# Re-pipelining of the post-attention group loop across the Pool, Activation, PE and Vector engines

A Trainium2 kernel in raw Bass, reviewed for correctness before it was run.

## The reference

~~~python
import numpy as np
import jax
import jax.numpy as jnp
def _softmax(x, axis=-1):
    return jax.nn.softmax(x, axis=axis)
def _gelu(x):
    return jax.nn.gelu(x, approximate=True)
def _silu(x):
    return jax.nn.silu(x)
def _sigmoid(x):
    return jax.nn.sigmoid(x)
def _layernorm(x, axis=-1, eps=1e-05):
    m = jnp.mean(x, axis=axis, keepdims=True)
    v = jnp.var(x, axis=axis, keepdims=True)
    return (x - m) / jnp.sqrt(v + eps)
def _scatter_add(tgt, idx, src, axis=0):
    return tgt.at[idx].add(src)
def _segment_sum(src, seg, n):
    return jax.ops.segment_sum(src, seg, n)
kernel_name = 'mk_sandwich_d1_jaxref_r8_dc7ed8'
def setup_inputs(seed: int=0):
    np.random.seed(seed)
    _w = jnp.asarray
    def _L0_attn_setup():
        import jax, jax.numpy as jnp
        import numpy as np
        B, S, HID = (4, 128, 128)
        H = 8
        HD = HID // H
        NQ = 8
        RATIO = 0.5
        FF = 4 * HID
        EPS_COS = 1e-08
        LN_EPS = 1e-05
        def _layernorm(x, g, b):
            m = jnp.mean(x, axis=-1, keepdims=True)
            v = jnp.var(x, axis=-1, keepdims=True)
            return (x - m) * jax.lax.rsqrt(v + LN_EPS) * g + b
        key = jax.random.key(seed)
        ks = jax.random.split(key, 24)
        sc = 0.02
        inp = {'x': jax.random.normal(ks[0], (B, S, HID), jnp.float32), 'Wq': jax.random.normal(ks[1], (H, HID, HD)) * sc, 'bq': jnp.zeros((H, HD)), 'Wk': jax.random.normal(ks[2], (H, HID, HD)) * sc, 'bk': jnp.zeros((H, HD)), 'Wv': jax.random.normal(ks[3], (H, HID, HD)) * sc, 'bv': jnp.zeros((H, HD)), 'Wc2q': jax.random.normal(ks[4], (H, HD, NQ)) * sc, 'bc2q': jnp.zeros((H, NQ)), 'Wo': jax.random.normal(ks[5], (HID, HID)) * sc, 'bo': jnp.zeros((HID,)), 'g1': jnp.ones((HID,)), 'beta1': jnp.zeros((HID,)), 'g2': jnp.ones((HID,)), 'beta2': jnp.zeros((HID,)), 'W1': jax.random.normal(ks[6], (HID, FF)) * sc, 'b1': jnp.zeros((FF,)), 'Wm': jax.random.normal(ks[7], (FF, NQ)) * sc, 'bm': jnp.zeros((NQ,)), 'Wqo': jax.random.normal(ks[8], (NQ, FF)) * sc, 'bqo': jnp.zeros((FF,)), 'W2': jax.random.normal(ks[9], (FF, HID)) * sc, 'b2': jnp.zeros((HID,))}
        return inp
    _L0_attn_in = _L0_attn_setup()
    def _L0_ffn_setup():
        import jax, jax.numpy as jnp
        import numpy as np
        NUM_EXPERTS = 8
        N_EMBD = 128
        D_FF = 4 * N_EMBD
        B, S = (4, 256)
        key = jax.random.key(seed)
        ks = jax.random.split(key, 6)
        x = jax.random.normal(ks[0], (B, S, N_EMBD), dtype=jnp.float32)
        gate_w = jax.random.normal(ks[1], (N_EMBD, NUM_EXPERTS), dtype=jnp.float32) * 0.02
        w1 = jax.random.normal(ks[2], (NUM_EXPERTS, N_EMBD, D_FF), dtype=jnp.float32) * 0.02
        b1 = jnp.zeros((NUM_EXPERTS, D_FF), dtype=jnp.float32)
        w2 = jax.random.normal(ks[3], (NUM_EXPERTS, D_FF, N_EMBD), dtype=jnp.float32) * 0.02
        b2 = jnp.zeros((NUM_EXPERTS, N_EMBD), dtype=jnp.float32)
        return {'x': x, 'gate_w': gate_w, 'w1': w1, 'b1': b1, 'w2': w2, 'b2': b2}
    _L0_ffn_in = _L0_ffn_setup()
    _d = {'L0_attn_x': _L0_attn_in['x'], 'L0_attn_Wq': _L0_attn_in['Wq'], 'L0_attn_bq': _L0_attn_in['bq'], 'L0_attn_Wk': _L0_attn_in['Wk'], 'L0_attn_bk': _L0_attn_in['bk'], 'L0_attn_Wv': _L0_attn_in['Wv'], 'L0_attn_bv': _L0_attn_in['bv'], 'L0_attn_Wc2q': _L0_attn_in['Wc2q'], 'L0_attn_bc2q': _L0_attn_in['bc2q'], 'L0_attn_Wo': _L0_attn_in['Wo'], 'L0_attn_bo': _L0_attn_in['bo'], 'L0_attn_g1': _L0_attn_in['g1'], 'L0_attn_beta1': _L0_attn_in['beta1'], 'L0_attn_g2': _L0_attn_in['g2'], 'L0_attn_beta2': _L0_attn_in['beta2'], 'L0_attn_W1': _L0_attn_in['W1'], 'L0_attn_b1': _L0_attn_in['b1'], 'L0_attn_Wm': _L0_attn_in['Wm'], 'L0_attn_bm': _L0_attn_in['bm'], 'L0_attn_Wqo': _L0_attn_in['Wqo'], 'L0_attn_bqo': _L0_attn_in['bqo'], 'L0_attn_W2': _L0_attn_in['W2'], 'L0_attn_b2': _L0_attn_in['b2'], 'L0_ffn_gate_w': _L0_ffn_in['gate_w'], 'L0_ffn_w1': _L0_ffn_in['w1'], 'L0_ffn_b1': _L0_ffn_in['b1'], 'L0_ffn_w2': _L0_ffn_in['w2'], 'L0_ffn_b2': _L0_ffn_in['b2']}
    _x0 = _d['L0_attn_x']
    _d['L0_attn_x'] = jax.random.normal(jax.random.fold_in(jax.random.key(seed), 1), (16, 256, 128), dtype=_x0.dtype)
    del _x0
    return _d
def reference(L0_attn_x, L0_attn_Wq, L0_attn_bq, L0_attn_Wk, L0_attn_bk, L0_attn_Wv, L0_attn_bv, L0_attn_Wc2q, L0_attn_bc2q, L0_attn_Wo, L0_attn_bo, L0_attn_g1, L0_attn_beta1, L0_attn_g2, L0_attn_beta2, L0_attn_W1, L0_attn_b1, L0_attn_Wm, L0_attn_bm, L0_attn_Wqo, L0_attn_bqo, L0_attn_W2, L0_attn_b2, L0_ffn_gate_w, L0_ffn_w1, L0_ffn_b1, L0_ffn_w2, L0_ffn_b2):
    def _L0_attn_ref(x, Wq, bq, Wk, bk, Wv, bv, Wc2q, bc2q, Wo, bo, g1, beta1, g2, beta2, W1, b1, Wm, bm, Wqo, bqo, W2, b2):
        import jax, jax.numpy as jnp
        import numpy as np
        B, S, HID = (4, 128, 128)
        H = 8
        HD = HID // H
        NQ = 8
        RATIO = 0.5
        FF = 4 * HID
        EPS_COS = 1e-08
        LN_EPS = 1e-05
        def _layernorm(x, g, b):
            m = jnp.mean(x, axis=-1, keepdims=True)
            v = jnp.var(x, axis=-1, keepdims=True)
            return (x - m) * jax.lax.rsqrt(v + LN_EPS) * g + b
        Q = jnp.einsum('bsh,nhd->bnsd', x, Wq) + bq[None, :, None, :]
        K = jnp.einsum('bsh,nhd->bnsd', x, Wk) + bk[None, :, None, :]
        V = jnp.einsum('bsh,nhd->bnsd', x, Wv) + bv[None, :, None, :]
        qq = jnp.einsum('bnsd,ndq->bnsq', Q, Wc2q) + bc2q[None, :, None, :]
        kq = jnp.einsum('bnsd,ndq->bnsq', K, Wc2q) + bc2q[None, :, None, :]
        qn = jnp.linalg.norm(qq, axis=-1)
        kn = jnp.linalg.norm(kq, axis=-1)
        dots = jnp.einsum('bnsq,bntq->bnst', qq, kq)
        fid = dots / jnp.maximum(qn[..., :, None] * kn[..., None, :], EPS_COS)
        qw = fid * (1.0 + 0.1 * jnp.sin(fid * jnp.pi))
        cw = jnp.einsum('bnsd,bntd->bnst', Q, K) / np.sqrt(HD).astype(np.float32)
        aw = RATIO * qw + (1.0 - RATIO) * cw
        probs = jax.nn.softmax(aw, axis=-1)
        heads = jnp.einsum('bnst,bntd->bnsd', probs, V)
        attn = heads.transpose(0, 2, 1, 3).reshape(x.shape[0], x.shape[1], HID)
        attn = attn @ Wo + bo
        x1 = _layernorm(x + attn, g1, beta1)
        h = x1 @ W1 + b1
        qm = h @ Wm + bm
        qe = jnp.tanh(qm) * jnp.cos(qm * (jnp.pi / 4))
        ha = qe @ Wqo + bqo
        ff = ha @ W2 + b2
        out = _layernorm(x1 + ff, g2, beta2)
        return out
    def _L0_ffn_ref(x, gate_w, w1, b1, w2, b2):
        import jax, jax.numpy as jnp
        import numpy as np
        NUM_EXPERTS = 8
        N_EMBD = 128
        D_FF = 4 * N_EMBD
        B, S = (4, 256)
        Bb, Ss, D = x.shape
        x_flat = x.reshape(-1, D)
        router_logits = x_flat @ gate_w
        router_probs = jax.nn.softmax(router_logits, axis=-1)
        expert_idx = jnp.argmax(router_probs, axis=-1)
        expert_w = jnp.take_along_axis(router_probs, expert_idx[:, None], axis=1)[:, 0]
        out = jnp.zeros_like(x_flat)
        for e in range(NUM_EXPERTS):
            h = jax.nn.gelu(x_flat @ w1[e] + b1[e], approximate=False)
            y = h @ w2[e] + b2[e]
            sel = expert_idx == e
            out = out + jnp.where(sel, expert_w, 0.0)[:, None] * y
        return out.reshape(Bb, Ss, D)
    x = L0_attn_x
    x = x + _layernorm(_L0_attn_ref(_layernorm(x, axis=-1), L0_attn_Wq, L0_attn_bq, L0_attn_Wk, L0_attn_bk, L0_attn_Wv, L0_attn_bv, L0_attn_Wc2q, L0_attn_bc2q, L0_attn_Wo, L0_attn_bo, L0_attn_g1, L0_attn_beta1, L0_attn_g2, L0_attn_beta2, L0_attn_W1, L0_attn_b1, L0_attn_Wm, L0_attn_bm, L0_attn_Wqo, L0_attn_bqo, L0_attn_W2, L0_attn_b2), axis=-1)
    x = x + _layernorm(_L0_ffn_ref(_layernorm(x, axis=-1), L0_ffn_gate_w, L0_ffn_w1, L0_ffn_b1, L0_ffn_w2, L0_ffn_b2), axis=-1)
    return x
_drawn_inputs = setup_inputs
def setup_inputs(seed=0):
    import zlib
    import numpy as np
    out = dict(_drawn_inputs(seed))
    spreads = {'L0_attn_bq': (0.0, 0.8),
     'L0_attn_bk': (0.0, 2.0),
     'L0_attn_bv': (0.0, 0.1),
     'L0_attn_bc2q': (0.0, 2.0),
     'L0_attn_bo': (0.0, 0.1),
     'L0_attn_g1': (1.0, 0.2),
     'L0_attn_beta1': (0.0, 0.1),
     'L0_attn_g2': (1.0, 0.2),
     'L0_attn_beta2': (0.0, 0.1),
     'L0_attn_b1': (0.0, 0.8),
     'L0_attn_bm': (0.0, 0.908),
     'L0_attn_bqo': (0.0, 0.1),
     'L0_attn_b2': (0.0, 0.1),
     'L0_ffn_b1': (0.0, 0.1),
     'L0_ffn_b2': (0.0, 0.1)}
    factors = {'L0_attn_Wq': 8.0,
     'L0_attn_Wk': 8.0,
     'L0_attn_Wv': 3.099,
     'L0_attn_Wc2q': 62.584,
     'L0_attn_W1': 4.124,
     'L0_attn_Wm': 3.587}
    for name, (base, spread) in spreads.items():
        noise = np.random.default_rng([zlib.crc32(name.encode()), seed]).standard_normal(out[name].shape)
        drawn = base * np.exp(spread * noise) if base else spread * noise
        out[name] = jnp.asarray(drawn.astype(out[name].dtype))
    for name, factor in factors.items():
        out[name] = (out[name] * factor).astype(out[name].dtype)
    return out
~~~

## The kernel before

This version passed the check below.

Parts that the change does not touch are left out, as marked.

~~~python
from contextlib import ExitStack
import concourse.bass as bass
from concourse import mybir
F32 = mybir.dt.float32
BF16 = mybir.dt.bfloat16
FP16 = mybir.dt.float16
I32 = mybir.dt.int32
ALU = mybir.AluOpType
ACT = mybir.ActivationFunctionType
AX_X = mybir.AxisListType.X
AX_XY = mybir.AxisListType.XY
RMAX = bass.bass_isa.ReduceOp.max
P = 128
PI = 3.141592653589793
LN_EPS = 1e-05
EPS_COS = 1e-08
MAGIC = 1.5 * 2.0 ** 23
def bass_sandwich(
    nc: bass.Bass,
    x_d: bass.AP, Wq: bass.AP, bq: bass.AP, Wk: bass.AP, bk: bass.AP, Wv: bass.AP, bv: bass.AP,
    Wc2q: bass.AP, bc2q: bass.AP, Wo: bass.AP, bo: bass.AP, g1: bass.AP, beta1: bass.AP,
    g2: bass.AP, beta2: bass.AP, W1: bass.AP, b1: bass.AP, Wm: bass.AP, bm: bass.AP,
# ... lines 23 to 25 left out
):
    NB, S, C = x_d.shape
    H, _, HD = Wq.shape
    NQ = Wc2q.shape[2]
    FF = W1.shape[1]
    NE, _, EF = ew1.shape
    assert C == P and H * HD == P and S == 2 * P and FF == 4 * P and EF == 4 * P
    TPB = S // P
    NT = NB * TPB
    GT = 4
    NG = NT // GT
    HW = NQ + HD
    SIDE = H * HW
    PW = 2 * SIDE + H * HD
    FC = FF // P
    EC = EF // P
    HP = H // 2
    UW = 2 * TPB * S
    VW = HD + 1
    KC = 6 * HD
    QBLK = 4 * NQ
    TS = 256
    RS = TS // P
    NS = NT * P // TS + NE
    ROW = 2 * C + 2
    assert PW == 512 and UW == 1024 and QBLK == 32
    ctx = ExitStack()
    with ctx:
        def sb(name, shape, dt=F32):
            return ctx.enter_context(nc.sbuf_tensor(name, shape, dt))
        def sem(name):
            return ctx.enter_context(nc.semaphore(name))
        ps = ctx.enter_context(nc.psum_tensor("ps", [P, 8, 512], F32))
# ... lines 59 to 101 left out
        xs_d = nc.dram_tensor("sorted_rows", [NS * TS, ROW], F32).ap()
# ... lines 103 to 135 left out
        DEPTH = 6
        def cut_up(flat, off, n, shape, depth):
            bufs = [flat[:, off + i * n:off + (i + 1) * n] for i in range(depth)]
            return bufs if shape is None else [v.rearrange("p (a n) -> p a n", a=shape) for v in bufs]
# ... lines 140 to 158 left out
        W_C = H * S
        OPW = 3 * W_C + 2 * S
# ... lines 161 to 172 left out
        W = [big[:, i, :, :] for i in range(2)]
# ... lines 174 to 277 left out
        T_BY = ["act", "dve", "act", "dve", "act", "act", "act"]
# ... lines 279 to 306 left out
        def _(sp):
# ... lines 308 to 315 left out
            sp.dma_start(wm_sb[:, :, :], Wm.rearrange("(c p) n -> p c n", p=P)).then_inc(post_loaded, 16)
            sp.dma_start(b1c[:, :], b1.rearrange("(c p) -> p c", p=P), allow_slow_non_contiguous=True).then_inc(post_loaded, 16)
            sp.dma_start(bm_row[:, :], bm.rearrange("(a n) -> a n", a=1)).then_inc(post_loaded, 16)
            sp.dma_start(wqo9[0:NQ, :], Wqo).then_inc(post_loaded, 16)
            sp.dma_start(wqo9[NQ:NQ + 1, :], bqo.rearrange("(a n) -> a n", a=1)).then_inc(post_loaded, 16)
            sp.dma_start(w2_sb[:, :, :], W2.rearrange("(c p) n -> p c n", p=P)).then_inc(post_loaded, 16)
            sp.dma_start(b2_row[:, :], b2.rearrange("(a n) -> a n", a=1)).then_inc(post_loaded, 16)
            sp.dma_start(wo_sb[:, :], Wo).then_inc(post_loaded, 16)
            for i, v in enumerate((bo, g1, beta1, g2, beta2)):
                sp.dma_start(vec_bc[:, i, :], v.partition_broadcast(P)).then_inc(post_loaded, 16)
            sp.dma_start(gw_sb[:, :], gate_w).then_inc(post_loaded, 16)
            sp.dma_start(eb1_sb[:, :, :], eb1.rearrange("e (c p) -> p e c", p=P), allow_slow_non_contiguous=True).then_inc(post_loaded, 16)
            sp.dma_start(eb2_sb[:, :], eb2.rearrange("e p -> p e"), allow_slow_non_contiguous=True).then_inc(post_loaded, 16)
            sp.wait_ge(zfill, 1)
            zc = NS * TS * ROW // P // 4
# ... lines 331 to 334 left out
            def tile_in(i, j):
                s = DEPTH * i + j
                e = sp.value_load(exp_i[0:1, s:s + 1] if isinstance(s, int) else exp_i[0:1, bass.ds(s, 1)],
                                  min_val=0, max_val=NE - 1)
                if exists(i - 1, j):
# ... lines 340 to 357 left out
        def _(pool):
# ... lines 359 to 372 left out
            nc.gpsimd.memset(e9[:, :], 0.0).then_inc(consts_ready, 1)
            nc.gpsimd.memset(qe[:, :, :], 1.0).then_inc(consts_ready, 1)
            nc.gpsimd.memset(ones[:, :], 1.0).then_inc(consts_ready, 1)
            pool.wait_ge(consts_ready, 14)
# ... lines 377 to 379 left out
            nc.gpsimd.iota(pref[:, :], pattern=[[-1, NE]], base=NE, channel_multiplier=0,
                           allow_small_or_imprecise_dtypes=True).then_inc(consts_ready, 1)
            nc.gpsimd.iota(tile_no[:, :], pattern=[[1, NS]], base=0, channel_multiplier=0,
                           allow_small_or_imprecise_dtypes=True).then_inc(consts_ready, 1)
            nc.gpsimd.iota(tok_id[:, :], pattern=[[P, NT]], base=1, channel_multiplier=1,
                           allow_small_or_imprecise_dtypes=True).then_inc(consts_ready, 1)
            def pool_rstd(g):
                pool.wait_ge(st_var, g + 1)
# ... lines 388 to 407 left out
            def prep_batch(b, slow):
# ... lines 409 to 415 left out
                for s, dst in ((0, cq_tok), (1, ck_tok)):
                    src = qk_view(t0, s, NQ, HW)
                    if not (isinstance(b, int) and b == 0):
                        pool.wait_ge(t_ps, (b - 1) * 7 + 2 + 2 * s)
                    a, c, e = (dst[:, :, :, o, :] for o in (1, 0, 2))
# ... lines 421 to 424 left out
                    pool.wait_ge(prep, b * 5 + 1 + s)
                if isinstance(b, int) and b == 0:
                    pool.wait_ge(inv_ready, 1)
                for s in (1, 0):
                    src = qk_view(t0, s, 0, NQ)
                    if not (isinstance(b, int) and b == 0):
                        pool.wait_ge(t_ps, (b - 1) * 7 + (6 if s else 7))
                    by = inv[:, bass.ds(t0, TPB), s * H:(s + 1) * H].unsqueeze(3).to_broadcast([P, TPB, H, NQ])
# ... lines 433 to 439 left out
                    else:
                        for tt in range(TPB):
                            for g in range(2):
                                flat = uk_tok[:, tt, 4 * g:4 * g + 4, :].rearrange("p h n -> p (h n)")
                                hi = diag_view(flat, 0)
                                lo = diag_view(flat, 2 * NQ)
                                u = scr_u[:, tt, 4 * g:4 * g + 4, :]
                                ub = u.unsqueeze(2).to_broadcast([P, 4, 2, NQ])
                                chained(nc.gpsimd.tensor_copy(hi, ub))
                                last = nc.gpsimd.tensor_tensor(lo, ub, hi, ALU.subtract)
                                if tt == TPB - 1 and g == 1:
                                    last.then_inc(prep, 1)
                                    pool.wait_ge(prep, b * 5 + 3)
                                else:
                                    chained(last)
                return t0
            def diag_view(flat, off):
                v = flat[:, off:off + 1]
                ap = [list(d) for d in v.ap]
                return bass.AP(v.tensor, v.offset, [ap[0], [P + QBLK, 4], [NQ, 2], [1, NQ]])
            PREP_STEPS = 3 + 3 + 1 + 4 + 3 + 2
            def prep_v(b, par):
                if not (isinstance(b, int) and b < 2):
                    pool.wait_ge(pv_done, b)
                v = vbuf[:, par, :, 0:H * VW].rearrange("p t (h n) -> p t h n", h=H)[:, :, :, 0:HD]
# ... lines 465 to 471 left out
            def rstd_c(k, name, n):
# ... lines 473 to 476 left out
                nc.gpsimd.tensor_tensor(ln[:, k, :, 9], ln[:, k, :, 8], mhalf[:, 0:GT], ALU.pow).then_inc(step["r_" + name], 1)
            def xnb(g):
                if not (isinstance(g, int) and g == 0):
                    pool.wait_ge(step["y"], g)
                nc.gpsimd.tensor_copy(xnb4, x_all[:, bass.ds(g * GT, GT), :]).then_inc(step["nb"], 1)
                pool.wait_ge(step["nb"], 2 * g + 1)
                apart(pool)
                for i in range(GT):
                    ts = nc.gpsimd.tensor_scalar(xnb4[:, i, :], xnb4[:, i, :], xstat[:, 0, i:i + 1], xstat[:, 1, i:i + 1],
                                                 ALU.subtract, ALU.mult)
                ts.then_inc(step["nb"], 1)
                pool.wait_ge(step["nb"], 2 * g + 2)
                nc.gpsimd.tensor_tensor(xnb4, xnb4, bo_bc.unsqueeze(1).to_broadcast([P, GT, C]), ALU.add).then_inc(step["xnb"], 1)
            def xstats(g):
                nc.gpsimd.tensor_copy(xstat[:, :, :], mv_all[:, :, bass.ds(g * GT, GT)]).then_inc(step["na"], 1)
                pool.wait_ge(step["na"], g + 1)
            def c_body(g, one_, two, more):
                if one_:
                    rstd_c(0, "a", g)
                if two:
                    rstd_c(1, "b", g - 1)
                if more:
                    xstats(g + 1)
                    xnb(g + 1)
                if two:
                    rstd_c(2, "c", g - 1)
                    rstd_c(3, "d", g - 1)
                    pool.wait_ge(step["xr"], g)
                    nc.gpsimd.tensor_copy(proj[:, bass.ds((g - 1) * GT, GT), 0:C], xr4)
                    nc.gpsimd.tensor_copy(proj[:, bass.ds((g - 1) * GT, GT), 2 * C + 1], tok_id[:, bass.ds((g - 1) * GT, GT)]).then_inc(step["rows"], 1)
            xstats(0)
            xnb(0)
            c_loop(pool, c_body)
            pool.wait_ge(rsem["i"], 1)
            pool.wait_ge(step["rows"], NG + 1)
            pool.wait_ge(z_stored, 64)
            for t in range(NT):
                nc.gpsimd.indirect_dma_start(xs_d, bass.IndirectOffsetOnAxis(ap=sl_i[:, t:t + 1], axis=0),
                                             proj[:, t, 0:ROW], None).then_inc(scat, 16)
            out2 = out.rearrange("b s c -> (b s) c")
            def f_rstd(i, j):
                s = DEPTH * i + j
                par = j % 2
                pool.wait_ge(fs["var"], s + 1)
                apart(pool)
                nc.gpsimd.tensor_scalar(fst[:, par, :, 8], fst[:, par, :, 7], LN_EPS, None, ALU.add).then_inc(fs["veps"], 1)
                pool.wait_ge(fs["veps"], s + 1)
                nc.gpsimd.tensor_tensor(fst[:, par, :, 9], fst[:, par, :, 8], mhalf[:, 0:RS], ALU.pow).then_inc(fs["r"], 1)
            def f_store(i, j):
                s = DEPTH * i + j
                pool.wait_ge(fs["idx"], s + 1)
                pool.wait_ge(fs["res"], s + 1)
# ... lines 529 to 541 left out
        def _(act):
# ... lines 543 to 550 left out
            act.wait_ge(set_pe, 1)
            nc.scalar.copy(wT[:, :, :].rearrange("p a n -> p (a n)"), ps[:, 4, 0:2 * P]).then_inc(set_cp, 1)
            with act.Fori(0, NG) as g:
                act.wait_ge(xnT_ps, g + 2)
                act.wait_ge(proj_ps, g * GT + 1)
                nc.scalar.copy(gb[:, 1, :, :].rearrange("p t n -> p (t n)"), tbank).then_inc(xnT_ready, 1)
            act.wait_ge(nrm, 1)
            n2f = n2[:, :, :].rearrange("p t h -> p (t h)")
            nc.scalar.activation(inv[:, :, :].rearrange("p t h -> p (t h)"), n2f, ACT.Sqrt).then_inc(nrm_root, 1)
            def body(b, par, first, last, slow):
                def sin(n):
# ... lines 562 to 564 left out
                    else:
                        act.wait_ge(unit_ready, 3 * HP * b + HP + n + 1)
                        src = slot[(HP + n) % 3]
                    if n == 0 and not (isinstance(b, int) and b < 2):
                        act.wait_ge(pv_done, b)
                    nc.scalar.activation(W[par][:, n, :], src, ACT.Sin, scale=PI * (1 - 1e-6)).then_inc(sin_ready, 1)
                def evac(n, b1, par1):
                    act.wait_ge(t_ps, 7 * b1 + n + 1)
                    dst, src = t_dst(par1, n)
                    nc.scalar.copy(dst, src).then_inc(t_act, 1)
                def nxt(n):
                    if not last:
                        evac(n, b + 1, 1 - par)
                if first:
# ... lines 579 to 586 left out
                for n in range(HP):
                    act.wait_ge(z_ready, HP * b + n + 1)
                    nc.scalar.activation(W[par][:, n, :], W[par][:, n, :], ACT.Exp).then_inc(p_ready, 1)
                    if n == 0 and not first:
                        act.wait_ge(pv_done, b + 1)
                        act.wait_ge(h_tr, b)
                        nc.scalar.copy(hT[:, :], hbank).then_inc(h_sb, 1)
                    if n in (1, 2):
                        nxt(2 * n)
                if last:
                    act.wait_ge(pv_done, b + 2)
                    act.wait_ge(h_tr, b + 1)
                    nc.scalar.copy(hT[:, :], hbank).then_inc(h_sb, 1)
            act.wait_ge(z_stored, 64)
            either(act, body)
            def flat(v):
                return v.rearrange("p t n -> p (t n)")
            def copy_at(g):
                if not (isinstance(g, int) and g == 0):
                    act.wait_ge(step["at_ps"], g)
                nc.scalar.copy(at4, proj[:, bass.ds(g * GT, GT), 0:C]).then_inc(step["at"], 1)
            def c_body(g, one_, two, more):
                if one_:
                    act.wait_ge(step["at_ps"], g + 1)
                    nc.scalar.copy(flat(aT4), ps[:, 0, :]).then_inc(step["aT"], 1)
                    if more:
                        copy_at(g + 1)
                    act.wait_ge(step["x1_ps"], g + 1)
                    nc.scalar.copy(flat(x1T4), ps[:, 2, :]).then_inc(step["x1T"], 1)
                    act.wait_ge(step["v0"], g + 1)
                    nc.scalar.activation(qm[:, 2, :, :], qm[:, 0, :, :], ACT.Tanh).then_inc(step["tanh"], 1)
                    act.wait_ge(step["ang"], g + 1)
                    nc.scalar.activation(qm[:, 3, :, :], qm[:, 1, :, :], ACT.Sin, bias=halfpi[:, 0:1], scale=-2 * PI).then_inc(step["cos"], 1)
                if two:
                    act.wait_ge(step["xr_ps"], g)
                    nc.scalar.copy(flat(xrT4), ps[:, 6, :]).then_inc(step["xrT"], 1)
                if one_:
                    act.wait_ge(step["qe_ps"], g + 1)
                    nc.scalar.copy(qeT[:, :], ps[0:NQ + 1, 4, :]).then_inc(step["qeT"], 1)
            act.wait_ge(h_done, NB + 1)
            copy_at(0)
            c_loop(act, c_body)
            act.wait_ge(rsem["e"], 1)
            nc.scalar.activation(rt[:, 1, :, :], rt[:, 1, :, :], ACT.Exp).then_inc(rsem["s"], 1)
            def f_xT(i, j):
                act.wait_ge(fs["xT_ps"], DEPTH * i + j + 1)
                nc.scalar.copy(fxT[j % 2], ps[:, 0, 0:TS]).then_inc(fs["xT"], 1)
            def f_body(i, j):
                s = DEPTH * i + j
                par = j % 2
                for c in range(EC):
                    if c % 2 == 0:
                        act.wait_ge(fs["h_ps"], s * (EC // 2) + c // 2 + 1)
                    bias = fbias[:, s, c:c + 1] if isinstance(s, int) else fbias[:, bass.ds(s, 1), c:c + 1].rearrange("p s c -> p (s c)")
                    nc.scalar.activation(fg[par][:, c, :], ps[:, 1 + 2 * par + c // 2, (c % 2) * TS:(c % 2 + 1) * TS], ACT.Gelu,
                                         bias=bias).then_inc(fs["g"], 1)
                if exists(*after(i, j, 2)):
                    f_xT(*after(i, j, 2))
                act.wait_ge(fs["y_ps"], s + 1)
                bias = fbias[:, s, EC:EC + 1] if isinstance(s, int) else fbias[:, bass.ds(s, 1), EC:EC + 1].rearrange("p s c -> p (s c)")
                nc.scalar.activation(fyT[par], ps[:, 5 + 2 * par, 0:TS], ACT.Identity, bias=bias).then_inc(fs["yT"], 1)
            f_xT(0, 0)
            f_xT(0, 1)
# ... lines 650 to 652 left out
        def _(pe):
# ... lines 654 to 665 left out
            for i in range(2):
                nc.tensor.matmul(ps[:, 5, i * w:(i + 1) * w], wT[:, i, :], bdiag[:, :], start=True, stop=True)
            for i in range(2):
                mm = nc.tensor.matmul(ps[:, 5, (2 + i) * w:(3 + i) * w], bcol_bc[:, i, :], bdiag[:, :], start=True, stop=True)
            mm.then_inc(set_pe, 1)
            with pe.Fori(0, NG) as g:
# ... lines 672 to 678 left out
                for i in range(GT):
                    pe.wait_ge(proj_ready, g * GT + i + 1)
                    nc.tensor.matmul(ps[:, i, :], gb[:, 1, i, :], wcat[:, :], start=True, stop=True).then_inc(proj_ps, 1)
            pe.wait_ge(post_loaded, 16 * 17)
            pe.wait_ge(consts_ready, 16)
# ... lines 684 to 693 left out
            for i in range(FC):
                nc.tensor.matmul(ps[:, 3, 0:NQ], b1c_bc[:, i, :], wm_sb[:, i, :], start=(i == 0), stop=False)
            nc.tensor.matmul(ps[:, 3, 0:NQ], one[:, :], bm_row[:, :], start=False, stop=True)
            for i in range(FC):
                nc.tensor.matmul(ps[0:NQ + 1, 4, 0:C], wqoT[:, i, :], w2_sb[:, i, :], start=(i == 0), stop=False)
            nc.tensor.matmul(ps[0:NQ + 1, 4, 0:C], e9[:, :], b2_row[:, :], start=False, stop=True).then_inc(set_pe, 1)
            pe.wait_ge(set_cp, 7)
            def body(b, par, first, last, slow):
                def scores(k):
                    if 3 <= k < 2 * HP + 3:
                        pe.wait_ge(unit_free, 2 * HP * b + k - 2)
                    elif k >= 2 * HP + 3:
                        pe.wait_ge(z_ready, HP * b + k - 2 * HP - 2)
                    elif not first:
                        pe.wait_ge(z_ready, HP * b + k - 2)
                    return slot[k % 3]
                def guard_unit(n):
                    pe.wait_ge(g_mask, HP * b + n + 1)
                    o = scores(HP + n + 1)
                    for h in range(2):
                        for kt in range(TPB):
                            c = (h * TPB + kt) * S
                            mm = nc.tensor.matmul(o[:, c:c + S], g_row[:, S + kt * P:S + (kt + 1) * P],
                                                  g_qrow[:, h * S:(h + 1) * S], start=True, stop=True)
                    mm.then_inc(g_ps, 1)
                    pe.wait_ge(g_min, HP * b + n + 1)
# ... lines 720 to 728 left out
                def max_unit(n):
                    o = scores(n)
                    for h in range(2):
                        for qt in range(TPB):
                            c = (h * TPB + qt) * S
                            mm = nc.tensor.matmul(o[:, c:c + S], cqT[par][0:KC, 2 * n + h, qt * P:(qt + 1) * P],
                                                  ckT[par][0:KC, 2 * n + h, :], start=True, stop=True)
                    mm.then_inc(unit_ready, 1)
                def cos_unit(n):
                    o = scores(HP + n)
                    for h in range(2):
                        for kt in range(TPB):
                            c = (h * TPB + kt) * S
                            mm = nc.tensor.matmul(o[:, c:c + S], ukT[par][:, 2 * n + h, kt * P:(kt + 1) * P],
                                                  uqT[par][:, n // 2, :], start=True, stop=True)
                    mm.then_inc(unit_ready, 1)
                    if slow:
                        guard_unit(n)
                def logit_unit(n):
                    o = scores(2 * HP + n)
                    for h in range(2):
                        for kt in range(TPB):
                            c = (h * TPB + kt) * S
                            mm = nc.tensor.matmul(o[:, c:c + S], ckT[par][0:KC + 2, 2 * n + h, kt * P:(kt + 1) * P],
                                                  cqT[par][0:KC + 2, 2 * n + h, :], start=True, stop=True)
                    mm.then_inc(unit_ready, 1)
                def trans(n, b1):
                    pe.wait_ge(prep, b1 * 5 + [1, 1, 2, 2, 3, 3, 4][n])
                    bank_free(b1, n)
                    if n == 0 and not (isinstance(b1, int) and b1 == 0):
                        pe.wait_ge(m_T, 2 * b1)
                    for tt in range(TPB):
# ... lines 761 to 775 left out
                def bank_free(b1, n):
                    a, d = act_before(b1, n), dve_before(b1, n)
                    if not (isinstance(a, int) and a == 0):
                        pe.wait_ge(t_act, a)
                    if not (isinstance(d, int) and d == 0):
                        pe.wait_ge(t_dve, d)
                def nxt(n):
                    if not last:
                        trans(n, b + 1)
                def maxima(r):
# ... lines 786 to 795 left out
                def pv(b1, par1, g):
# ... lines 797 to 800 left out
                    for kt in range(TPB):
                        for j in range(4):
                            h = 4 * g + j
                            c = ((h % 2) * TPB + kt) * S
                            mm = nc.tensor.matmul(hbank[32 * j:32 * j + 32, g * S:(g + 1) * S],
                                                  vbuf[:, par1, kt, h * VW:h * VW + 32],
                                                  W[par1][:, h // 2, c:c + S], start=(kt == 0), stop=(kt == 1),
                                                  skip_group_check=True)
                    if g == 1:
                        mm.then_inc(pv_done, 1)
# ... lines 811 to 837 left out
                cos_unit(2)
                if not slow:
                    maxima(0)
                    maxima(1)
                if not first:
                    pv(b - 1, 1 - par, 0)
                cos_unit(3)
# ... lines 845 to 848 left out
                logit_unit(1)
                if not first:
                    pv(b - 1, 1 - par, 1)
                nxt(2)
                logit_unit(2)
                if not first:
                    heads_back(b - 1)
                nxt(3)
                logit_unit(3)
                nxt(4)
                if last:
                    pv(b, par, 0)
                    pv(b, par, 1)
                    heads_back(b)
            either(pe, body)
            def turned(bank, src, n=GT):
                for i in range(n):
                    mm = nc.tensor.transpose(bank[:, i * P:(i + 1) * P], src[:, i, :], ident[:, :])
                return mm
            def c_body(g, one_, two, more):
                if one_:
                    pe.wait_ge(step["at"], g + 1)
                    turned(ps[:, 0, :], at4).then_inc(step["at_ps"], 1)
                    pe.wait_ge(step["aT"], g + 1)
                    for i in range(GT):
                        mm = nc.tensor.matmul(ps[:, 1, i * P:(i + 1) * P], aT4[:, i, :], wo_sb[:, :], start=True, stop=True)
                    mm.then_inc(step["wo_ps"], 1)
                if two:
                    pe.wait_ge(step["qeT"], g)
                    for i in range(GT):
                        mm = nc.tensor.matmul(ps[:, 5, i * P:(i + 1) * P], qeT[:, i * P:(i + 1) * P], wB[:, :], start=True, stop=True)
                    mm.then_inc(step["ff_ps"], 1)
                if one_:
                    pe.wait_ge(step["x1"], g + 1)
                    turned(ps[:, 2, :], x14).then_inc(step["x1_ps"], 1)
                    pe.wait_ge(step["x1T"], g + 1)
                    for i in range(GT):
                        mm = nc.tensor.matmul(ps[:, 3, i * NQ:(i + 1) * NQ], x1T4[:, i, :], wA[:, :], start=True, stop=True)
                    mm.then_inc(step["qm_ps"], 1)
                if two:
                    pe.wait_ge(step["xr"], g)
                    turned(ps[:, 6, :], xr4).then_inc(step["xr_ps"], 1)
                if one_:
                    pe.wait_ge(step["qe"], g + 1)
                    for i in range(GT):
                        mm = nc.tensor.transpose(ps[0:NQ + 1, 4, i * P:(i + 1) * P], qe[:, i, :], ident[:, :])
                    mm.then_inc(step["qe_ps"], 1)
                if two:
                    pe.wait_ge(step["xrT"], g)
                    for i in range(GT):
                        mm = nc.tensor.matmul(ps[:, 7, i * NE:(i + 1) * NE], xrT4[:, i, :], gw_sb[:, :], start=True, stop=True)
                    mm.then_inc(step["lg_ps"], 1)
            pe.wait_ge(h_done, NB + 1)
            c_loop(pe, c_body)
            pe.wait_ge(rsem["p"], 1)
            m = rt[:, 0, :, :].rearrange("p t e -> p (t e)")
            nc.tensor.matmul(ps[:, 0, 0:NT * NE], tri[:, :], m, start=True, stop=True)
            nc.tensor.matmul(ps[:, 1, 0:NT * NE], ones[:, :], m, start=True, stop=True).then_inc(rsem["p"], 1)
            def f_in(i, j):
                s = DEPTH * i + j
                pe.wait_ge(f_rows[j], 16 * (i + 1))
                if exists(*after(i, j, -1)):
                    pe.wait_ge(fs["xT"], s)
                for t in range(RS):
                    mm = nc.tensor.transpose(ps[:, 0, t * P:(t + 1) * P], frow[j][:, t, 0:C], ident[:, :])
                mm.then_inc(fs["xT_ps"], 1)
            def f_up(i, j):
                s = DEPTH * i + j
                par = j % 2
                pe.wait_ge(f_w[j], 32 * (i + 1))
                pe.wait_ge(fs["xT"], s + 1)
                for c in range(EC):
                    mm = nc.tensor.matmul(ps[:, 1 + 2 * par + c // 2, (c % 2) * TS:(c % 2 + 1) * TS],
                                          fw1[j][:, c * P:(c + 1) * P], fxT[par], start=True, stop=True)
                    if c % 2 == 1:
                        mm.then_inc(fs["h_ps"], 1)
# ... lines 925 to 953 left out
        def _(dve):
# ... lines 955 to 1041 left out
            invf = inv[:, :, :].rearrange("p t h -> p (t h)")
            y2 = gb[:, 3, :, :].rearrange("p t n -> p (t n)")
            dve.wait_ge(nrm_root, 1)
            nc.vector.reciprocal(invf, invf).then_inc(nrm, 1)
            dve.wait_ge(nrm, 2)
            nc.vector.tensor_tensor(y2, invf, invf, ALU.mult).then_inc(nrm, 1)
            dve.wait_ge(nrm, 3)
            nc.vector.tensor_tensor(y2, y2, n2f, ALU.mult).then_inc(nrm, 1)
            dve.wait_ge(nrm, 4)
            nc.vector.tensor_scalar(y2, y2, -0.5, 1.5, ALU.mult, ALU.add).then_inc(nrm, 1)
            dve.wait_ge(nrm, 5)
            nc.vector.tensor_tensor(invf, invf, y2, ALU.mult).then_inc(inv_ready, 1)
            dve.wait_ge(flag_all, 3)
            nc.vector.tensor_tensor(small[:, 6:7], small[:, 4:5], small[:, 5:6], ALU.mult).then_inc(flag_all, 1)
# ... lines 1056 to 1059 left out
            nc.vector.tensor_copy(bA_bc[:, :], ps[:, 3, 0:NQ]).then_inc(set_cp, 1)
            nc.vector.tensor_copy(wB[:, :], ps[0:NQ + 1, 4, 0:C]).then_inc(set_cp, 1)
            for i in range(2):
                cp = nc.vector.memset(ckT[i][96:98, :, :], 1.0)
            cp.then_inc(t_dve, 1)
            def body(b, par, first, last, slow):
                def top(n):
                    if slow and n == 0:
                        norms()
                    dve.wait_ge(unit_ready, 3 * HP * b + n + 1)
# ... lines 1070 to 1107 left out
                def nxt(n):
                    if not last:
                        evac(n, b + 1, 1 - par)
                def maxima():
# ... lines 1112 to 1139 left out
                weight(0)
                if not slow:
                    maxima_out(1)
                weight(1)
# ... lines 1144 to 1149 left out
                nxt(3)
                if not first:
                    heads(b - 1)
                logits(3)
# ... lines 1154 to 1174 left out
            def c_body(g, one_, two, more):
                if one_:
                    dve.wait_ge(step["wo_ps"], g + 1)
                    dve.wait_ge(step["xnb"], g + 1)
                    nc.vector.tensor_tensor(y4, ps[:, 1, :].rearrange("p (t n) -> p t n", t=GT), xnb4, ALU.add).then_inc(step["y"], 1)
                    dve.wait_ge(step["y"], g + 1)
                    stats_c(0, "a", lambda i: y4[:, i, :], g)
                if two:
                    dve.wait_ge(step["ff_ps"], g)
                    nc.vector.tensor_tensor(yy4, ps[:, 5, :].rearrange("p (t n) -> p t n", t=GT), x14, ALU.add).then_inc(step["y2"], 1)
                    dve.wait_ge(step["y2"], g)
                    stats_c(1, "b", lambda i: yy4[:, i, :], g - 1)
                if one_:
                    dve.wait_ge(step["r_a"], g + 1)
                    affine(0, y4, x14, g1_bc, be1_bc, step["v3"], g).then_inc(step["x1"], 1)
                if two:
                    dve.wait_ge(step["r_b"], g)
                    affine(1, yy4, o4, g2_bc, be2_bc, step["x2a"], g - 1).then_inc(step["o"], 1)
                    dve.wait_ge(step["o"], g)
                    stats_c(2, "c", lambda i: o4[:, i, :], g - 1)
                if one_:
                    dve.wait_ge(step["qm_ps"], g + 1)
                    nc.vector.tensor_tensor(qm[:, 0, :, :], ps[:, 3, 0:GT * NQ].rearrange("p (t n) -> p t n", t=GT),
                                            bA_bc[:, :].unsqueeze(1).to_broadcast([P, GT, NQ]), ALU.add).then_inc(step["v0"], 1)
                    dve.wait_ge(step["v0"], g + 1)
                    nc.vector.tensor_scalar(qm[:, 1, :, :], qm[:, 0, :, :], 0.125, MAGIC, ALU.mult, ALU.add).then_inc(step["v1"], 1)
                    dve.wait_ge(step["v1"], 2 * g + 1)
                    nc.vector.tensor_scalar(qm[:, 1, :, :], qm[:, 1, :, :], -MAGIC, None, ALU.add).then_inc(step["v1"], 1)
                    dve.wait_ge(step["v1"], 2 * g + 2)
                    nc.vector.scalar_tensor_tensor(qm[:, 1, :, :], qm[:, 0, :, :], 0.125, qm[:, 1, :, :], ALU.mult, ALU.subtract).then_inc(step["v2"], 1)
                    dve.wait_ge(step["v2"], 3 * g + 1)
                    nc.vector.scalar_tensor_tensor(qm[:, 1, :, :], qm[:, 1, :, :], -1.0, qm[:, 1, :, :], ALU.mult, ALU.max).then_inc(step["v2"], 1)
                    dve.wait_ge(step["v2"], 3 * g + 2)
                    nc.vector.tensor_scalar(qm[:, 1, :, :], qm[:, 1, :, :], 0.5, None, ALU.min).then_inc(step["ang"], 1)
                    nc.vector.sem_inc(step["v2"], 1)
                if two:
                    dve.wait_ge(step["r_c"], g)
                    for i in range(GT):
                        s1 = nc.vector.tensor_scalar(o4[:, i, :], o4[:, i, :], ln[:, 2, i, 6:7], ln[:, 2, i, 9:10], ALU.subtract, ALU.mult)
                    s1.then_inc(step["nrm_o"], 1)
                    dve.wait_ge(step["nrm_o"], g)
                    t0 = (g - 1) * GT
                    nc.vector.tensor_tensor(proj[:, bass.ds(t0, GT), C:2 * C], o4, x_all[:, bass.ds(t0, GT), :], ALU.add).then_inc(step["x2"], 1)
                    dve.wait_ge(step["x2"], g)
                    apart(dve)
                    x2t = lambda i: proj[:, bass.ds(t0 + i, 1), C:2 * C].rearrange("p t c -> p (t c)")
                    stats_c(3, "d", x2t, g - 1)
                if one_:
                    dve.wait_ge(step["tanh"], g + 1)
                    dve.wait_ge(step["cos"], g + 1)
                    nc.vector.tensor_tensor(qe[:, :, 0:NQ], qm[:, 2, :, :], qm[:, 3, :, :], ALU.mult).then_inc(step["qe"], 1)
                if two:
                    dve.wait_ge(step["r_d"], g)
                    dve.wait_ge(step["rows"], g)
                    for i in range(GT):
                        s1 = nc.vector.tensor_scalar(xr4[:, i, :], x2t(i), ln[:, 3, i, 6:7], ln[:, 3, i, 9:10], ALU.subtract, ALU.mult)
                    s1.then_inc(step["xr"], 1)
                    dve.wait_ge(step["lg_ps"], g)
                    nc.vector.tensor_copy(lg[:, bass.ds(t0, GT), :], ps[:, 7, 0:GT * NE].rearrange("p (t e) -> p t e", t=GT)).then_inc(step["lg"], 1)
            c_loop(dve, c_body)
            steps = [0]
            def own(ins):
                steps[0] += 1
                ins.then_inc(rsem["d"], 1)
                dve.wait_ge(rsem["d"], steps[0])
            def over_e(v):
                return v.unsqueeze(2).to_broadcast([P, NT, NE])
            dve.wait_ge(step["lg"], NG)
            own(nc.vector.tensor_reduce(rs[:, 0, :], lg[:, :, :], AX_X, ALU.max))
            nc.vector.tensor_tensor(rt[:, 1, :, :], lg[:, :, :], over_e(rs[:, 0, :]), ALU.subtract).then_inc(rsem["e"], 1)
            own(nc.vector.tensor_tensor(rt[:, 2, :, :], lg[:, :, :], over_e(rs[:, 0, :]), ALU.is_equal))
            own(nc.vector.tensor_tensor(rt[:, 2, :, :], rt[:, 2, :, :], pref[:, :].unsqueeze(1).to_broadcast([P, NT, NE]), ALU.mult))
# ... lines 1247 to 1327 left out
_INS = ['L0_attn_x', 'L0_attn_Wq', 'L0_attn_bq', 'L0_attn_Wk', 'L0_attn_bk', 'L0_attn_Wv', 'L0_attn_bv',
# ... lines 1329 to 1332 left out
_OUTS = [((16, 256, 128), 'float32')]
def kernel(**inputs):
# ... lines 1335 to 1340 left out
    for name in _INS:
        a = _np.ascontiguousarray(inputs[name])
        arrays[f"in_{name}_dram"] = a
        args.append(nc.dram_tensor(f"in_{name}_dram", a.shape, _mybir.dt.from_np(a.dtype), kind="ExternalInput").ap())
    for i, (shape, dtype) in enumerate(_OUTS):
        dt = _mybir.dt.from_np(_np.dtype(dtype))
        args.append(nc.dram_tensor(f"out_{i}_dram", shape, dt, kind="ExternalOutput").ap())
# ... lines 1348 to 1352 left out
~~~

## The change

The post-attention loop handles NG = 8 groups of four token tiles, with `one_` covering the current group and `two` the tail of the previous one. The change takes the head transposes and the `Wo` projection out of the start of a trip and issues them for the next group in the middle of the current trip (`project_heads`, `copy_aT`), so that the next trip can begin with its residual add. The feed-forward matmul moves into the trip that produces `qeT`. Pool prepares the next residual input after it has stored the finished rows, and Vector forms `qe` before the last statistics, so that no engine waits for work it could already have had.

~~~diff
--- before.py
+++ after.py
@@ -494,17 +494,17 @@
                 if one_:
                     rstd_c(0, "a", g)
                 if two:
                     rstd_c(1, "b", g - 1)
-                if more:
-                    xstats(g + 1)
-                    xnb(g + 1)
                 if two:
                     rstd_c(2, "c", g - 1)
                     rstd_c(3, "d", g - 1)
                     pool.wait_ge(step["xr"], g)
                     nc.gpsimd.tensor_copy(proj[:, bass.ds((g - 1) * GT, GT), 0:C], xr4)
                     nc.gpsimd.tensor_copy(proj[:, bass.ds((g - 1) * GT, GT), 2 * C + 1], tok_id[:, bass.ds((g - 1) * GT, GT)]).then_inc(step["rows"], 1)
+                if more:
+                    xstats(g + 1)
+                    xnb(g + 1)
             xstats(0)
             xnb(0)
             c_loop(pool, c_body)
             pool.wait_ge(rsem["i"], 1)
@@ -605,27 +605,33 @@
                 if not (isinstance(g, int) and g == 0):
                     act.wait_ge(step["at_ps"], g)
                 nc.scalar.copy(at4, proj[:, bass.ds(g * GT, GT), 0:C]).then_inc(step["at"], 1)
             def c_body(g, one_, two, more):
+                if more:
+                    copy_at(g + 1)
                 if one_:
-                    act.wait_ge(step["at_ps"], g + 1)
-                    nc.scalar.copy(flat(aT4), ps[:, 0, :]).then_inc(step["aT"], 1)
-                    if more:
-                        copy_at(g + 1)
                     act.wait_ge(step["x1_ps"], g + 1)
                     nc.scalar.copy(flat(x1T4), ps[:, 2, :]).then_inc(step["x1T"], 1)
                     act.wait_ge(step["v0"], g + 1)
                     nc.scalar.activation(qm[:, 2, :, :], qm[:, 0, :, :], ACT.Tanh).then_inc(step["tanh"], 1)
+                if more:
+                    copy_aT(g + 1)
+                if one_:
                     act.wait_ge(step["ang"], g + 1)
                     nc.scalar.activation(qm[:, 3, :, :], qm[:, 1, :, :], ACT.Sin, bias=halfpi[:, 0:1], scale=-2 * PI).then_inc(step["cos"], 1)
+                    act.wait_ge(step["qe_ps"], g + 1)
+                    nc.scalar.copy(qeT[:, :], ps[0:NQ + 1, 4, :]).then_inc(step["qeT"], 1)
                 if two:
                     act.wait_ge(step["xr_ps"], g)
                     nc.scalar.copy(flat(xrT4), ps[:, 6, :]).then_inc(step["xrT"], 1)
-                if one_:
-                    act.wait_ge(step["qe_ps"], g + 1)
-                    nc.scalar.copy(qeT[:, :], ps[0:NQ + 1, 4, :]).then_inc(step["qeT"], 1)
+            def copy_aT(g):
+                act.wait_ge(step["at_ps"], g + 1)
+                if not (isinstance(g, int) and g == 0):
+                    act.wait_ge(step["wo_ps"], g)
+                nc.scalar.copy(flat(aT4), ps[:, 0, :]).then_inc(step["aT"], 1)
             act.wait_ge(h_done, NB + 1)
             copy_at(0)
+            copy_aT(0)
             c_loop(act, c_body)
             act.wait_ge(rsem["e"], 1)
             nc.scalar.activation(rt[:, 1, :, :], rt[:, 1, :, :], ACT.Exp).then_inc(rsem["s"], 1)
             def f_xT(i, j):
@@ -866,40 +872,45 @@
                     mm = nc.tensor.transpose(bank[:, i * P:(i + 1) * P], src[:, i, :], ident[:, :])
                 return mm
             def c_body(g, one_, two, more):
                 if one_:
-                    pe.wait_ge(step["at"], g + 1)
-                    turned(ps[:, 0, :], at4).then_inc(step["at_ps"], 1)
-                    pe.wait_ge(step["aT"], g + 1)
-                    for i in range(GT):
-                        mm = nc.tensor.matmul(ps[:, 1, i * P:(i + 1) * P], aT4[:, i, :], wo_sb[:, :], start=True, stop=True)
-                    mm.then_inc(step["wo_ps"], 1)
-                if two:
-                    pe.wait_ge(step["qeT"], g)
-                    for i in range(GT):
-                        mm = nc.tensor.matmul(ps[:, 5, i * P:(i + 1) * P], qeT[:, i * P:(i + 1) * P], wB[:, :], start=True, stop=True)
-                    mm.then_inc(step["ff_ps"], 1)
-                if one_:
                     pe.wait_ge(step["x1"], g + 1)
                     turned(ps[:, 2, :], x14).then_inc(step["x1_ps"], 1)
                     pe.wait_ge(step["x1T"], g + 1)
                     for i in range(GT):
                         mm = nc.tensor.matmul(ps[:, 3, i * NQ:(i + 1) * NQ], x1T4[:, i, :], wA[:, :], start=True, stop=True)
                     mm.then_inc(step["qm_ps"], 1)
-                if two:
-                    pe.wait_ge(step["xr"], g)
-                    turned(ps[:, 6, :], xr4).then_inc(step["xr_ps"], 1)
+                if more:
+                    project_heads(g + 1)
                 if one_:
                     pe.wait_ge(step["qe"], g + 1)
                     for i in range(GT):
                         mm = nc.tensor.transpose(ps[0:NQ + 1, 4, i * P:(i + 1) * P], qe[:, i, :], ident[:, :])
                     mm.then_inc(step["qe_ps"], 1)
+                    pe.wait_ge(step["qeT"], g + 1)
+                    if two:
+                        pe.wait_ge(step["y2"], g)
+                    for i in range(GT):
+                        mm = nc.tensor.matmul(ps[:, 5, i * P:(i + 1) * P], qeT[:, i * P:(i + 1) * P], wB[:, :], start=True, stop=True)
+                    mm.then_inc(step["ff_ps"], 1)
                 if two:
+                    pe.wait_ge(step["xr"], g)
+                    turned(ps[:, 6, :], xr4).then_inc(step["xr_ps"], 1)
                     pe.wait_ge(step["xrT"], g)
                     for i in range(GT):
                         mm = nc.tensor.matmul(ps[:, 7, i * NE:(i + 1) * NE], xrT4[:, i, :], gw_sb[:, :], start=True, stop=True)
                     mm.then_inc(step["lg_ps"], 1)
+            def project_heads(g):
+                pe.wait_ge(step["at"], g + 1)
+                turned(ps[:, 0, :], at4).then_inc(step["at_ps"], 1)
+                pe.wait_ge(step["aT"], g + 1)
+                if not (isinstance(g, int) and g == 0):
+                    pe.wait_ge(step["y"], g)
+                for i in range(GT):
+                    mm = nc.tensor.matmul(ps[:, 1, i * P:(i + 1) * P], aT4[:, i, :], wo_sb[:, :], start=True, stop=True)
+                mm.then_inc(step["wo_ps"], 1)
             pe.wait_ge(h_done, NB + 1)
+            project_heads(0)
             c_loop(pe, c_body)
             pe.wait_ge(rsem["p"], 1)
             m = rt[:, 0, :, :].rearrange("p t e -> p (t e)")
             nc.tensor.matmul(ps[:, 0, 0:NT * NE], tri[:, :], m, start=True, stop=True)
@@ -1214,16 +1225,17 @@
                     s1.then_inc(step["nrm_o"], 1)
                     dve.wait_ge(step["nrm_o"], g)
                     t0 = (g - 1) * GT
                     nc.vector.tensor_tensor(proj[:, bass.ds(t0, GT), C:2 * C], o4, x_all[:, bass.ds(t0, GT), :], ALU.add).then_inc(step["x2"], 1)
+                if one_:
+                    dve.wait_ge(step["tanh"], g + 1)
+                    dve.wait_ge(step["cos"], g + 1)
+                    nc.vector.tensor_tensor(qe[:, :, 0:NQ], qm[:, 2, :, :], qm[:, 3, :, :], ALU.mult).then_inc(step["qe"], 1)
+                if two:
                     dve.wait_ge(step["x2"], g)
                     apart(dve)
                     x2t = lambda i: proj[:, bass.ds(t0 + i, 1), C:2 * C].rearrange("p t c -> p (t c)")
                     stats_c(3, "d", x2t, g - 1)
-                if one_:
-                    dve.wait_ge(step["tanh"], g + 1)
-                    dve.wait_ge(step["cos"], g + 1)
-                    nc.vector.tensor_tensor(qe[:, :, 0:NQ], qm[:, 2, :, :], qm[:, 3, :, :], ALU.mult).then_inc(step["qe"], 1)
                 if two:
                     dve.wait_ge(step["r_d"], g)
                     dve.wait_ge(step["rows"], g)
                     for i in range(GT):
~~~

## The check

The check is the build for the chip, then a run in the instruction-level simulator with its race detector on. The run must end, and the outputs must be finite and agree with the reference within bounds. The ways it can end:

A. it passes
B. a data race: two accesses to the same memory (SBUF, PSUM or DRAM) that nothing orders, a PSUM bank conflict among them
C. a semaphore race: a wait that different increments can meet, or an increment or clear that is not ordered with a wait and can change what the wait sees
D. deadlock or hang: instructions wait on each other for ever, whether the build finds the cycle, the simulator stops, or the run times out
E. NaN or inf turns up in an output or on the way
F. wrong values: finite, but they differ from the reference by more than the check allows
G. a read of memory that was never written or still holds another tile's data, or an access out of bounds
H. the build refuses the kernel: no space, an operand or instruction that the hardware rules do not allow, or a check of the builder such as low-precision accumulation
I. the chip stops the program with an error

## The review, before the run

`c_loop` is not shown. The flags imply trip 0 without `two`, middle trips with all flags, trip NG-1 without `more`, and trip NG with only `two`.

**Deadlock, trip g.**
- Vector starts on `wo_ps` ≥ g+1 (PE trip g-1, or `project_heads(0)`), `xnb` ≥ g+1 (Pool trip g-1) and `ff_ps` ≥ g (PE trip g-1). None needs trip g.
- Then `r_a`, `x1`, PE `x1_ps`, ACT `x1T`, PE `qm_ps`, Vector `v0`, ACT tanh.
- PE enters `project_heads(g+1)` needing `at` ≥ g+2, which ACT issued first in the trip. ACT `copy_aT(g+1)` needs `at_ps` ≥ g+2 and `wo_ps` ≥ g+1. PE then needs `aT` ≥ g+2 and `y` ≥ g+1, and `y` is already there.
- ACT cos, Vector `qe`, PE `qe_ps`, ACT `qeT`, PE `ff_ps`. Then statistics d, `r_d`, `xr`, with `xr_ps`, `xrT`, `lg_ps` last. ACT and PE agree that qe comes before xr.
- Pool takes `r_c`, `r_d`, `xr`, `rows`, then `xnb(g+1)`, needed only in Vector trip g+1. No cycle.
- Prologue: `copy_at(0)` feeds `project_heads(0)`, whose `at_ps` = 1 releases `copy_aT(0)`; `aT` = 1 releases the matmul.

**Counts.** `at`, `at_ps`, `aT` and `wo_ps` get one increment in the prologue and seven from `more`, making 8. `ff_ps` gets 8 from `one_`; Vector's last wait, in trip 8, is 8. `xnb` stays 8.

**PSUM banks.**
- Bank 0: PE rewrites it only after its own earlier `aT` wait, so ACT has read it.
- Bank 1: PE now runs a group ahead of Vector's read. `pe.wait_ge(step["y"], g)` inside `project_heads` covers group g-1 exactly, since `y` is g once that group is read.
- Bank 5: written in trip g while Vector may still read group g-1. `pe.wait_ge(step["y2"], g)` covers it; Vector's trip g makes `y2` equal g. Trip 0 skips the wait. The bank's first use is now one trip earlier, but still behind `h_done` ≥ NB+1, and bank 4 was already used in trip 0.
- Banks 2, 4 and 6: PE waits for the ACT copy (`x1T`, `qeT`, `xrT`) in the same trip. Banks 3 and 7 keep their chains through `x1` and `xr`.

**SBUF reuse.**
- `at4`: overwritten after `at_ps` ≥ g+1.
- `aT4`: overwritten after `wo_ps` ≥ g+1; the added wait in `copy_aT` is the right one.
- `qeT`: ACT writes group g after `qe_ps` ≥ g+1. That follows Vector's `qe`, which follows Vector's wait for `ff_ps` ≥ g, so PE has read the old copy.
- `qe`: Vector rewrites it after `ff_ps` ≥ g, later than the old transposes through `qe_ps` and `qeT`.
- `x14`: read for `yy4` before `affine` rewrites it; PE's read is closed by `qm_ps`.
- `qm`: slots 0 and 1 are rewritten after Vector's tanh and cos waits, slots 2 and 3 after ACT passed the previous `qe_ps`.
- `xnb4`: Pool waits for `y` ≥ g+1. `xr4` and `proj` keep the `rows` handshake; ACT reads group g+1 while Pool writes group g-1.
- `proj` columns C to 2C: `dve.wait_ge(step["x2"], g)` still precedes statistics d; only the unrelated `qe` product lies between.

**Semaphore races.** Each reordered semaphore has one visible incrementing engine, and waits are monotone.

**Build and numerics.** Operands, shapes and dtypes are unchanged. `project_heads` and `copy_aT` are defined before `c_loop` runs; `t0` and `x2t` are set under the same flag. `wB` is used a trip earlier but behind `set_cp` ≥ 7. No arithmetic changed.

**Least trust.** The allocation of the group buffers is not shown, and `aT4` now lives differently. If it shared space with `x1T4` or `xrT4`, the order would still hold: ACT writes `aT4` after tanh (past `qm_ps`), and PE consumes it before `xr_ps`. Bank 5's `y2` wait comes next, and its number works out.

A 90%, B 4%, C 1%, D 2%, E 0.5%, F 1%, G 0.5%, H 0.7%, I 0.3%
Forecast: A.

## The result

The version passed the check.

## Which parts matter

Each of these was run through the same check:

- the change without its part at lines 618 to 628 (from `act.wait_ge(step["ang"], g + 1)`) of the kernel before: deadlocked ("DeadlockException: Deadlock detected! / simulate(): machine quiescent with 45 timeline(s) still parked — deadlock: /   core 0 I-1898: parked on SemWait { wait: SyncWait { sync_type: semaphore, id: 160, ant_name: Some("c_x1_ps"), wait_mode: sem_ge_imm, wait_value: Some(1), wait_reg: None }, receive_overhead_ns: 8 }")
- the change without its part at lines 870 to 890 (from `pe.wait_ge(step["at"], g + 1)`) of the kernel before: failed with a data race ("RaceCondition: Single-core race (core 0) / READ(gb) without proper synchronization with prior op WRITE(gb) which is Activation instruction #246, but this READ is only synchronized with Activation instructions through #245. / Prior Instruction I-1898 : ACT TensorCopy wait:S[c_at_ps]>=1 out=[dt.float32@gb_set:[[5120, 128], [1, 512]]] in=[dt.float32@proj_set+2048:[[16384, 128], [512, 4], [1, 128]]]  update:S[c_at]++1")

## Why

The change holds because its halves agree on one schedule. Group g+1 is transposed and projected in the middle of trip g, and every engine was reordered to match. With NT = 32 and GT = 4, NG is 8. `c_loop` is left out, so the trip pattern used here (trips 0 to 8) is read off the flags.

**The aT handshake.** PE calls `project_heads(0)` before `c_loop`. There it stops at `pe.wait_ge(step["aT"], g + 1)`, which needs 1. Only `copy_aT(0)` in ACT's prologue gives that. The first shortened run, without the ACT part from the `ang` wait on, confirms this. That part holds `copy_aT` and its calls, while the old copy into `aT4` is deleted elsewhere, so nothing increments `aT`.

The printed waiter is parked on `c_x1_ps` ≥ 1, which is ACT's wait `g + 1` with g = 0. In code order PE is held earlier, in `project_heads(0)`, before `c_loop` and so before its `x1_ps` transposes. ACT waits for PE, and PE waits for an increment that no longer exists. The other parked timelines are not printed.

**Exactly one transpose of `at4` per group.** ACT refills `at4` after `act.wait_ge(step["at_ps"], g)`, so one `at_ps` must mean one finished reading of one group. The second shortened run keeps PE's old transposes at the start of the trip. By the reported line range, `project_heads(0)` stays as well, so group 0 is then read twice.

The named write waits for `c_at_ps>=1` and reads `proj_set+2048`. A tile of `proj` is 512 wide, so 2048 is tile 4, the start of group 1, and the write is `copy_at(1)`. The leftover PE read in trip 0 asks only for `at` ≥ 1, which the copy of group 0 meets. The message says the same: the read is synchronized one ACT instruction short. It does not name the reader; that it is PE's second transpose is inferred.

**ACT and PE agree on qe before xr.** PE now waits for `qeT` ≥ g+1 before it issues `xr_ps`, and ACT copies `qeT` before it waits for `xr_ps`. Had ACT kept xr first, it would stand at `xr_ps` ≥ g while PE, earlier in its own order, stood at `qeT`. That cycle would appear from trip 1. It is not run by itself: the first shortened run also reverts this order but stops before trip 1.

**The early writes to PSUM and `aT4`.** Bank 1 is refilled behind `pe.wait_ge(step["y"], g)`, `aT4` behind `act.wait_ge(step["wo_ps"], g)`, and bank 5 behind `pe.wait_ge(step["y2"], g)`. Each count matches the last reader. Longer chains give the same order:
- PE has already passed `x1` ≥ g+1, which Vector raises after `y`.
- ACT has already passed `v0` ≥ g+1, which lies behind `wo_ps`, `y`, `x1` and `qm_ps`.
- PE's `qeT` wait lies behind Vector's `qe`, which follows `y2` in the same trip.

By the code the three waits therefore seem to repeat an existing order. Whether the detector would accept the kernel without them is not run.

**Counts.** `at`, `at_ps`, `aT` and `wo_ps` get 1 + 7 = 8 increments. `ff_ps` moves from the `two` trips 1 to 8 to the `one_` trips 0 to 7, still 8, and Vector's last wait is 8.

The evidence does not settle whether the Pool reorder and Vector's earlier `qe` are needed, since no shortened run for them is shown. Nor does it show any gain in speed.

## On a chip

The simulator pass says nothing about the time gained, and nothing was run on a chip. The Trainium skill's page "PSUM — Partial Sum Buffer" says that two engines on one bank and quadrant at once raise an error and can return wrong data. That banks 1 and 5 escape this rests on the semaphore chains in the code and on the simulator's race detector.

## The review in hindsight

The forecast was right. The deciding step was tracing trip g across engines and then the prologue: "`copy_at(0)` feeds `project_heads(0)`, whose `at_ps` = 1 releases `copy_aT(0)`; `aT` = 1 releases the matmul." The first shortened run breaks that link and deadlocks. The line "`at4`: overwritten after `at_ps` ≥ g+1" names the order that the second run breaks by reading a group twice.

One point was left unsaid, though what was said is right. The review treats the new `y`, `y2` and `wo_ps` waits as what orders banks 1 and 5 and `aT4`, and places the `y2` wait next to least trust. Apart from noting in the deadlock list that `y` is already there, it did not name the chains through `x1`, `qe` and `v0`, which by the code already give that order. The places where the runs showed breakage were the pairings between ACT and PE.

## What to carry to other kernels

When work is hoisted into the previous trip, check that every engine that does a part of that work has both the new prologue call and the removal of the old call. In the shortened runs a missing producer gave a deadlock, and an old call that stayed gave a race. Check that the wait before a buffer is refilled covers every reading of the old filling, since a second reader can pass its own wait on a count that the old filling already met while the refill is under way. After a parked wait is reported, look for the engine that stopped earlier in its own code order.
